# A change to a kernel

A Trainium2 kernel in raw Bass for eight cores. Each change is traced through the code before it is run; then its result is given, and at the end why.

## The inputs

From the reference program:

~~~python
kernel_name = 'mk_sandwich_d1_jaxref_1024_85deba'
def setup_inputs(seed: int = 0):
    np.random.seed(seed)
    _w = jnp.asarray
    def _L0_attn_setup():
        import jax, jax.numpy as jnp
        import numpy as np
        B, S, D = (4, 2048, 1024)
        KD, VD = (1024, 1024)
        key = jax.random.key(seed)
        ks = jax.random.split(key, 9)
        sc_in = 1.0 / np.sqrt(D)
        sc_v = 1.0 / np.sqrt(VD)
        return {'x': jax.random.normal(ks[0], (B, S, D), dtype=jnp.float32), 'Wq': jax.random.normal(ks[1], (KD, D), dtype=jnp.float32) * sc_in, 'bq': jax.random.normal(ks[2], (KD,), dtype=jnp.float32) * 0.01, 'Wk': jax.random.normal(ks[3], (KD, D), dtype=jnp.float32) * sc_in, 'bk': jax.random.normal(ks[4], (KD,), dtype=jnp.float32) * 0.01, 'Wv': jax.random.normal(ks[5], (VD, D), dtype=jnp.float32) * sc_in, 'bv': jax.random.normal(ks[6], (VD,), dtype=jnp.float32) * 0.01, 'Wo': jax.random.normal(ks[7], (D, VD), dtype=jnp.float32) * sc_v, 'bo': jax.random.normal(ks[8], (D,), dtype=jnp.float32) * 0.01}
    _L0_attn_in = _L0_attn_setup()
    def _L0_ffn_setup():
        import jax, jax.numpy as jnp
        import numpy as np
        INT4_QMAX = 7.0
        def simulate_quantize_int4(w):
            scale = jnp.max(jnp.abs(w)) / INT4_QMAX
            q = jnp.clip(jnp.round(w / scale), -8.0, 7.0)
            return q * scale
        key = jax.random.key(seed)
        k_x, k_w, k_bias, k_a, k_b = jax.random.split(key, 5)
        d_in, features, rank = (1024, 1024, 16)
        x = jax.random.normal(k_x, (4, 8192, d_in), dtype=jnp.float32)
        kernel = jax.random.normal(k_w, (d_in, features), dtype=jnp.float32)
        bias = jax.random.normal(k_bias, (features,), dtype=jnp.float32)
        a = jax.random.normal(k_a, (d_in, rank), dtype=jnp.float32) * (1.0 / np.sqrt(d_in))
        b = jax.random.normal(k_b, (rank, features), dtype=jnp.float32) * 0.01
        return {'x': x, 'kernel': kernel, 'bias': bias, 'a': a, 'b': b}
    _L0_ffn_in = _L0_ffn_setup()
    _d = {
        "L0_attn_x": _L0_attn_in["x"],
        "L0_attn_Wq": _L0_attn_in["Wq"],
        "L0_attn_bq": _L0_attn_in["bq"],
        "L0_attn_Wk": _L0_attn_in["Wk"],
        "L0_attn_bk": _L0_attn_in["bk"],
        "L0_attn_Wv": _L0_attn_in["Wv"],
        "L0_attn_bv": _L0_attn_in["bv"],
        "L0_attn_Wo": _L0_attn_in["Wo"],
        "L0_attn_bo": _L0_attn_in["bo"],
        "L0_ffn_kernel": _L0_ffn_in["kernel"],
        "L0_ffn_bias": _L0_ffn_in["bias"],
        "L0_ffn_a": _L0_ffn_in["a"],
        "L0_ffn_b": _L0_ffn_in["b"],
    }
    _x0 = _d["L0_attn_x"]
    _d["L0_attn_x"] = jax.random.normal(jax.random.fold_in(jax.random.key(seed), 1), (16, 4096, 1024), dtype=_x0.dtype)
    del _x0
    return _d
~~~

## The kernel

This version passes the check below. Parts that the changes do not touch are left out, as marked.

~~~python
import numpy as np
from contextlib import ExitStack
import concourse.bass as bass
import concourse.mybir as mybir
from concourse.bass_utils import run_bass_kernel_spmd
F32 = mybir.dt.float32
BF16 = mybir.dt.bfloat16
AF = mybir.ActivationFunctionType
ALU = mybir.AluOpType
AX = mybir.AxisListType
D = 1024
SEQ = 4096
NSEQ = 2
EPS = 1e-5
NEGBIG = -1.0e30
# ... lines 16 to 86 left out
BORD = [(0, t) for t in (19, 31, 10, 30, 0, 29, 11, 28, 1, 27, 12, 26, 2, 25, 13, 24, 3, 23, 14, 22, 4, 21, 9, 20, 5, 18, 8, 17,
# ... lines 88 to 99 left out
def pieces(i):
    n = BORD[i][1] + 1
    return [(0, n)] if n <= 12 else [(0, n // 2), (n // 2, n)]
NB = len(BORD)
NPC = [len(pieces(i)) for i in range(NB)]
CP = [sum(NPC[:i]) for i in range(NB + 1)]
NCH = [(t + 4) // 4 for _, t in BORD]
CS = [sum(NCH[:i]) for i in range(NB + 1)]
# ... lines 108 to 114 left out
        elif st[0] in ("N", "V"):
# ... lines 116 to 118 left out
PNUM = {k: n for n, k in enumerate(PUSE)}
def build_nc():
    nc = bass.Bass("TRN2", target_bir_lowering=False, dynamic_dma_scratch_size=1024)
    x_in = nc.dram_tensor("x", [NSEQ, SEQ, D], F32, kind="ExternalInput").ap()
# ... lines 123 to 132 stand in the diff
    h_scr = nc.dram_tensor("h_scr", [8, 128, 4096], BF16, kind="Internal").ap()
    v_scr = nc.dram_tensor("v_scr", [8, 128, 4096], BF16, kind="Internal").ap()
# ... lines 135 to 142 stand in the diff
            return ec(nc.sbuf_tensor(name, [parts, cols], dt))
        def over(name, cols, dt):
            with nc.sbuf_tensor(name, [128, cols], dt) as t:
                pass
            return t
        with nc.sbuf_tensor("wqb", [128, 8192], BF16) as wqb, nc.sbuf_tensor("wkb", [128, 8192], BF16) as wkb:
            pass
        with nc.sbuf_tensor("wvb", [128, 8192], BF16) as wvb, nc.sbuf_tensor("hP2", [128, 4096], BF16) as hP2:
            pass
        with nc.sbuf_tensor("under_xe", [128, 16384], BF16), nc.sbuf_tensor("xe", [128, 4096], F32) as xe:
            pass
        with nc.sbuf_tensor("fbst", [128, 1024], F32) as fbst:
            pass
        hT = sb("hT", 8 * 4096, BF16)
        wst = over("wst", 16384, F32)
        V = sb("V", 8 * 4096, BF16)
        woTb = over("woTb", 8192, BF16)
        W = sb("W", 8192, BF16)
        with nc.sbuf_tensor("M", [128, 8192], BF16) as M:
            with nc.sbuf_tensor("hP", [128, 4096], BF16) as hP, nc.sbuf_tensor("bkB", [128, 1024], BF16) as bkB, \
                    nc.sbuf_tensor("bvB", [128, 1024], BF16) as bvB, nc.sbuf_tensor("bqb", [128, 8], BF16) as bqb:
                pass
            with nc.sbuf_tensor("N", [128, 8192], BF16) as N, nc.sbuf_tensor("Gst", [128, 4096], BF16) as Gst, \
                    nc.sbuf_tensor("u", [128, 1024], F32) as u, nc.sbuf_tensor("h", [128, 3072], BF16) as h:
                pass
        SA = sb("SA", 4096, F32)
        P = sb("P", 4096, BF16)
        PT = sb("PT", 2 * 4096, BF16)
# ... lines 171 to 188 stand in the diff
        g0 = sb("g0", 9, F32)
# ... lines 190 to 196 stand in the diff
            with nc.psum_tensor(name, [128, 1024], BF16) as t:
                pass
            return t
# ... lines 200 to 203 left out
        X0 = ps("X0", 512, F32)
        O = ps("O", 1024, F32)
        with nc.psum_tensor("T2", [128, 1024], BF16) as T2, nc.psum_tensor("T3", [128, 1024], BF16) as T3:
            pass
        F = ps("F", 1024, F32)
        TP = (T0, T1, T2, T3, T0, T2, T3, T0)
        SR, PP = (S0, S1, S2), (O, F)
# ... lines 211 to 218 stand in the diff
            sem(n) for n in ("bias_d", "castq_d", "castk_d", "castv_d", "casto_d", "ones_d"))
        m_d, m_eva, m_evv, u_d, u_ev, gc_d, gc_ev, bo_d, bo_ev, n_d, n_ev = (
            sem(n) for n in ("m_d", "m_eva", "m_evv", "u_d", "u_ev", "gc_d", "gc_ev", "bo_d", "bo_ev", "n_d", "n_ev"))
        x_ld = [sem(f"x_ld{i}") for i in range(4)]
        tp_d, tp_eva, tp_evv, idb_d = sem("tp_d"), sem("tp_eva"), sem("tp_evv"), sem("idb_d")
        xe_ld = [sem(f"xe_ld{i}") for i in range(4)]
        a_bn, a_ag, a_ve, a_r, a_nb, h_d, c_d, c0_d = (
            sem(n) for n in ("a_bn", "a_ag", "a_ve", "a_r", "a_nb", "h_d", "c_d", "c0_d"))
        g_d, g_ev, v_d, v_ev = (sem(n) for n in ("g_d", "g_ev", "v_d", "v_ev"))
        dram_st = [sem(f"dram_st{i}") for i in range(4)]
        hs_st = [sem(f"hs_st{i}") for i in range(8)]
        vs_st = [sem(f"vs_st{i}") for i in range(8)]
        fm_d, fq_d, fs_d, fw_d, fz_d, fb4_d = (sem(n) for n in ("fm_d", "fq_d", "fs_d", "fw_d", "fz_d", "fb4_d"))
        gq_ld = [sem(f"gq_ld{i}") for i in range(3)]
        hl_ld = [sem(f"hl_ld{i}") for i in range(8)]
        vl_ld = [sem(f"vl_ld{i}") for i in range(8)]
        s_d, abs_d, mk_d, mx_d, mm_d, nm_d, exp_d, pv_d = (
# ... lines 236 to 247 stand in the diff
                e.wait_ge(m_evv, 7)
                return
            if num == 1:
                e.wait_ge(m_eva, 8)
                e.wait_ge(m_evv, 8)
# ... lines 253 to 259 stand in the diff
                e.wait_ge(n_ev, i + 1)
            else:
                e.wait_ge(v_ev, i + 1)
        def sA(n, lo, hi=None):
            b = (n % 4) * 24
            return stA[:, b + lo:b + (lo + 1 if hi is None else hi)]
        def sB(i, lo, hi=None):
            b = (i % 4) * 64
            return st[:, b + lo:b + (lo + 1 if hi is None else hi)]
        def xs(i):
            return xr[:, (i % 4) * 1024:(i % 4 + 1) * 1024]
        def xa(n):
            return xe[:, (n - 4) * 1024:(n - 3) * 1024] if 4 <= n < 8 else xs(n)
# ... lines 273 to 280 left out
        def part(i, j, hh):
            o = 1024 * (4 * i + 2 * j + hh)
            return wst[:, o:o + 1024]
# ... lines 284 to 289 left out
        def tensor_prog(t):
            def merge(k, c, hh):
                mm = t.matmul(out=MB[c % 4 + 4 * hh], lhsT=wqb[:, k * 1024 + c * 128:k * 1024 + (c + 1) * 128],
# ... lines 293 to 299 stand in the diff
                    merge(k, c, 0)
# ... lines 301 to 306 stand in the diff
                for c in range(4, 8):
                    if k == 0:
                        t.wait_ge(m_evv if c % 2 else m_eva, c // 2 - 1)
                    merge(k, c, 0)
            for c in range(4, 8):
                t.wait_ge(m_evv if c % 2 else m_eva, c // 2 + 1)
                for k in range(8):
# ... lines 314 to 320 stand in the diff
                    t.matmul(out=S0[:, c:c + 1], lhsT=wkb[:, k * 1024 + c * 128:k * 1024 + (c + 1) * 128],
                             rhs=bqb[:, k:k + 1], start=(k == 0), stop=(k == 7))
            for k in range(8):
                mm = t.matmul(out=S0[:, 8:9], lhsT=bkB[:, k * 128:(k + 1) * 128], rhs=bqb[:, k:k + 1],
# ... lines 325 to 339 stand in the diff
                if i + 1 < NB:
                    scores(t, i + 1)
# ... lines 342 to 352 left out
        def first_t(t, n):
            t.wait_ge(h_d, n + 1)
            if n == 0:
                t.wait_ge(idb_d, 1)
                t.wait_ge(m_evv, 6)
            elif n == 1:
                t.wait_ge(m_eva, 6)
            elif n < 4:
                t.wait_ge(m_eva, 8)
                t.wait_ge(m_evv, 8)
            else:
                tp_free(t, (0, 2, 3, 4)[n - 4])
            for dc in range(8):
                mm = t.transpose(out=TP[n][:, dc * 128:(dc + 1) * 128], in_=hs(n)[:, dc * 128:(dc + 1) * 128], identity=identb[:])
            mm.then_inc(tp_d, 1)
        def tensor_a(t, kind, a=0, c=0):
# ... lines 369 to 372 left out
            elif kind == "G":
# ... lines 374 to 392 left out
                for dc in range(8):
                    mm = t.matmul(out=SR[n % 3][:], lhsT=M[:, dc * 1024 + c * 128:dc * 1024 + (c + 1) * 128],
# ... lines 395 to 397 left out
            elif kind == "bo":
# ... lines 399 to 403 left out
                for hh in range(2):
                    for k in range(8):
                        mm = t.matmul(out=PP[num % 2][:, hh * 512:(hh + 1) * 512], lhsT=bvB[:, k * 128:(k + 1) * 128],
# ... lines 407 to 409 left out
            elif kind == "N":
# ... lines 411 to 413 left out
                for k in range(8):
                    for hh in range(2):
                        mm = t.matmul(out=PP[num % 2][:, hh * 512:(hh + 1) * 512],
# ... lines 417 to 420 left out
            elif kind == "V":
# ... lines 422 to 425 left out
                for dc in range(8):
                    if n == 0:
                        t.wait_ge(n_ev, dc + 1)
                    for hh in range(2):
                        mm = t.matmul(out=PP[num % 2][:, hh * 512:(hh + 1) * 512],
# ... lines 431 to 451 left out
        def scores(t, i):
            seq, tile = BORD[i]
            t.wait_ge(gq_ld[i % 3], 16 * (i // 3 + 1))
            for c in range(NCH[i]):
# ... lines 456 to 464 left out
                for dc in range(8):
                    mm = t.matmul(out=SR[(j + 2) % 3][:, 0:wd], lhsT=gq(i)[:, dc * 128:(dc + 1) * 128],
                                  rhs=hT[:, sl * 4096 + dc * 512:sl * 4096 + dc * 512 + wd],
                                  start=(dc == 0), stop=(dc == 7))
                mm.then_inc(s_d, 1)
        def values(t, i):
            seq, tile = BORD[i]
            if i == NB - 1:
                t.wait_ge(z_d, NB - 4)
# ... lines 474 to 477 left out
            for h0, h1 in ((0, 1), (1, 2)) if i == NB - 1 else ((0, 2),):
                for blk in range(tile + 1):
                    for p, (lo, hi) in enumerate(pieces(i)):
# ... lines 481 to 485 left out
                    for hh in range(h0, h1):
                        mm = t.matmul(out=values_pair(i)[:, hh * 512:(hh + 1) * 512],
# ... lines 488 to 490 left out
                mm.then_inc(pv_d, 1)
        def ffn(t, i):
# ... lines 493 to 504 stand in the diff
            elif i == NB - 3:
                t.wait_ge(x1_d, NB - 1)
            elif i == NB - 2:
                t.wait_ge(x1_d, NB)
            elif i == NB - 1:
                t.wait_ge(z_d, NB - 3)
            elif i:
                t.wait_ge(z_d, i)
# ... lines 513 to 516 left out
            for h0, h1 in ((0, 1), (1, 2)) if i == NB - 1 else ((0, 2),):
                for dc in range(8):
                    for hh in range(h0, h1):
                        t.matmul(out=ffn_bank(i, hh), lhsT=h2T[:, o + dc * 128:o + (dc + 1) * 128],
                                 rhs=W[:, dc * 1024 + hh * 512:dc * 1024 + (hh + 1) * 512], start=(dc == 0), stop=False)
                t.wait_ge(xa_ev, i + 1)
                for hh in range(h0, h1):
                    mm = t.matmul(out=ffn_bank(i, hh), lhsT=xaT[:, (i % 2) * 128:(i % 2 + 1) * 128],
                                  rhs=B4[:, hh * 512:(hh + 1) * 512], start=False, stop=True)
                mm.then_inc(ff_d, 1)
        def vector_prog(v):
# ... lines 528 to 544 stand in the diff
            m_evac_v(v, 3, 1)
            cast_q(v, 2, 1)
            cast_q(v, 3, 1)
            v.tensor_copy(out=identb[:], in_=identf[:]).then_inc(idb_d, 1)
# ... lines 549 to 553 left out
            stats(v, 2)
            stats(v, 3)
            m_evac_v(v, 7, 1)
# ... lines 557 to 574 stand in the diff
                    if first and here:
                        xa_evac(v, i - 2)
                    attn_out(v, i - 1)
                    if early and not first and here:
                        xa_evac(v, i - 2)
                    attn_out2(v, i - 1)
                if i + 1 < NB:
                    row_max(v, i + 1, i - 2 if here and not early else None)
# ... lines 583 to 593 left out
            xa_evac(v, NB - 1)
            ffn_sum(v, NB - 3)
            ffn_stats(v, NB - 2)
# ... lines 597 to 602 stand in the diff
            else:
                v.wait_ge(w_ld[2 * i], 16)
            for k in (2 * i, 2 * i + 1):
                v.tensor_copy(out=wqb[:, k * 1024 + 512 * hh:k * 1024 + 512 * hh + 512],
                              in_=part(i, 0, hh)[:, (k % 2) * 512:(k % 2) * 512 + 512]).then_inc(castq_d, 1)
# ... lines 608 to 612 left out
        def first_t_evac(e, n):
            e.wait_ge(tp_d, n + 1)
            g = AORD[n // 4][1]
            dst = hT[:, g * 4096:(g + 1) * 4096].rearrange("p (dc j) -> p dc j", dc=8)[:, :, (n % 4) * 128:(n % 4 + 1) * 128]
            src = TP[n].ap().rearrange("p (dc j) -> p dc j", dc=8)
            if n % 2:
                e.tensor_copy(out=dst, in_=src).then_inc(tp_evv, 1)
            else:
                e.activation(out=dst, in_=src, func=AF.Identity, scale=1.0).then_inc(tp_eva, 1)
        def stats(v, n):
            xt = xa(n)
# ... lines 624 to 629 left out
            v.bn_stats(out=sA(n, 0, 6), in_=xt[:, 0:512])
            v.bn_stats(out=sA(n, 6, 12), in_=xt[:, 512:1024]).then_inc(a_bn, 1)
            v.wait_ge(a_bn, n + 1)
            v.bn_aggr(out=sA(n, 12, 14), in_=sA(n, 0, 12)).then_inc(a_ag, 1)
        def vector_a(v, kind, a=0, c=0):
            if kind == "L":
                stats(v, a)
            elif kind == "PT" and a % 2:
                first_t_evac(v, a)
# ... lines 639 to 641 left out
                merge_cast(v, a, c)
            elif kind == "J":
                n = a
# ... lines 645 to 656 stand in the diff
                v.wait_ge(gc_ev, 1)
                v.tensor_add(out=cq[:, seq * 32 + tt:seq * 32 + tt + 1], in0=sA(n, 16), in1=g0[:, 8:9]).then_inc(c0_d, 1)
            elif kind == "bo":
                v.wait_ge(bo_d, 1)
                v.wait_ge(bo_ld, 16)
# ... lines 662 to 676 left out
            elif kind == "fkmax":
                v.wait_ge(w_ld[a], 48)
                v.tensor_reduce(out=fq[:, a:a + 1], in_=wst[:, a * 1024:(a + 1) * 1024], axis=AX.X, op=ALU.max,
                                apply_absolute_value=True).then_inc(fm_d, 1)
                if a == 0:
                    v.wait_ge(fm_d, 8)
                    v.tensor_reduce(out=fq[:, 8:9], in_=fq[:, 0:8], axis=AX.X, op=ALU.max).then_inc(fs_d, 1)
            elif kind == "Q" and a == 0:
                v.wait_ge(fq_d, 1)
                v.tensor_reduce(out=fq[0:1, 9:10], in_=X0[0:1, 0:128], axis=AX.X, op=ALU.max).then_inc(fs_d, 1)
# ... lines 687 to 691 left out
                v.tensor_scalar(out=fq[0:1, 13:14], in0=fq[0:1, 12:13], scalar1=fq[0:1, 12:13], scalar2=EPS,
                                op0=ALU.mult, op1=ALU.mult).then_inc(fs_d, 1)
            elif kind == "Q":
                v.wait_ge(fq_d, 2)
                v.tensor_copy(out=fq[:, 16:18], in_=X0[:, 128:130]).then_inc(fs_d, 1)
                v.wait_ge(fs_d, 6)
            elif kind == "ZB":
                v.wait_ge(fb_ld, 80)
                v.tensor_scalar_mul(out=B4[:], in0=fbst[:], scalar1=fq[:, 16:17]).then_inc(fb4_d, 1)
            elif kind == "Z":
                v.tensor_scalar(out=wst[:, a * 1024:(a + 1) * 1024], in0=wst[:, a * 1024:(a + 1) * 1024],
                                scalar1=fq[:, 16:17], scalar2=MAGIC, op0=ALU.mult, op1=ALU.add).then_inc(fz_d, 1)
                v.wait_ge(fz_d, 9 - a)
                v.tensor_scalar(out=W[:, a * 1024:(a + 1) * 1024], in0=wst[:, a * 1024:(a + 1) * 1024],
                                scalar1=MAGIC, scalar2=7.0, op0=ALU.subtract, op1=ALU.min).then_inc(fw_d, 1)
        def row_max(v, i, xa):
# ... lines 708 to 719 stand in the diff
            if NCH[i] > 1:
                v.reduce_max(out=sB(i, 53), in_=sB(i, 54, 54 + NCH[i]), axis=AX.X).then_inc(mm_d, 1)
                src = sB(i, 53)
            else:
                v.tensor_copy(out=sB(i, 53), in_=sB(i, 54)).then_inc(mm_d, 1)
                src = sB(i, 53)
            v.wait_ge(mm_d, i + 1)
            v.tensor_scalar_mul(out=sB(i, 62), in0=src, scalar1=-1.0).then_inc(nm_d, 1)
# ... lines 728 to 736 stand in the diff
            if i == NB - 1:
                v.wait_ge(pv_d, NB + 1)
            v.bn_stats(out=sB(i, 6, 12), in_=values_pair(i)[:, 512:1024]).then_inc(ob_d, 1)
            v.wait_ge(ob_d, i + 1)
            v.bn_aggr(out=sB(i, 12, 14), in_=sB(i, 0, 12)).then_inc(oa_d, 1)
        def attn_out(v, i):
            v.wait_ge(x_ld[i % 4], 16 * ((NA + i) // 4))
            v.wait_ge(or_d, i + 1)
            v.scalar_tensor_tensor(out=xs(i), in0=values_pair(i)[:], scalar=sB(i, 15), in1=xs(i), op0=ALU.mult,
                                   op1=ALU.add).then_inc(x1_d, 1)
        def attn_out2(v, i):
            v.wait_ge(x1_d, i + 1)
            v.bn_stats(out=sB(i, 20, 26), in_=xs(i)[:, 0:512])
            v.bn_stats(out=sB(i, 26, 32), in_=xs(i)[:, 512:1024]).then_inc(xb_d, 1)
            v.wait_ge(xb_d, i + 1)
            v.bn_aggr(out=sB(i, 32, 34), in_=sB(i, 20, 32)).then_inc(xg_d, 1)
        def ffn_stats(v, i):
            v.wait_ge(ff_d, i + 1)
            v.bn_stats(out=sB(i, 36, 42), in_=ffn_bank(i, 0))
            if i == NB - 1:
                v.wait_ge(ff_d, NB + 1)
            v.bn_stats(out=sB(i, 42, 48), in_=ffn_bank(i, 1)).then_inc(fb_d, 1)
            v.wait_ge(fb_d, i + 1)
            v.bn_aggr(out=sB(i, 48, 50), in_=sB(i, 36, 48)).then_inc(fg_d, 1)
        def ffn_sum(v, i):
            v.wait_ge(fr_d, i + 1)
            if i not in (NB - 4, NB - 1):
                v.scalar_tensor_tensor(out=xs(i), in0=(O if i == NB - 3 else F)[:], scalar=sB(i, 50), in1=xs(i), op0=ALU.mult,
                                       op1=ALU.add).then_inc(z_d, 1)
                return
# ... lines 767 to 786 stand in the diff
            for i in range(1, 4):
                cast_k(s, i, 1)
# ... lines 789 to 792 left out
            m_evac_s(s, 4, 1)
            ln1(s, 0)
# ... lines 795 to 802 stand in the diff
            s.wait_ge(v_d, NA)
            softmax(s, 0)
            for i in range(NB + 1):
                if i + 1 < NB:
                    for c in range(min(5, NCH[i + 1])):
                        scores_abs(s, i + 1, c)
                        if c == min(2, NCH[i + 1]) - 1 and i >= 3:
# ... lines 810 to 812 left out
                if 0 <= i - 1 < NB:
# ... lines 814 to 816 left out
                    s.activation(out=h2[:, ((i - 1) % 2) * 1024:((i - 1) % 2 + 1) * 1024], in_=xs(i - 1), func=AF.Identity,
                                 bias=sB(i - 1, 35), scale=sB(i - 1, 34)).then_inc(h2_d, 1)
                if 0 <= i + 1 < NB:
                    for c in range(5, NCH[i + 1]):
                        scores_abs(s, i + 1, c)
                    softmax(s, i + 1)
# ... lines 823 to 833 stand in the diff
            s.activation(out=xs(i), in_=xs(i), func=AF.Identity, bias=sB(i, 52), scale=1.0).then_inc(y_d, 1)
            seq, tile = BORD[i]
            s.wait_ge(y_d, i + 1)
            s.dma_start(out=y_out[seq, tile * 128:(tile + 1) * 128, :], in_=xs(i)).then_inc(dram_st[i % 4], 16)
        def reload(s, sl, values):
# ... lines 839 to 842 left out
            else:
                s.wait_ge(hs_st[7 - sl], 16)
# ... lines 845 to 851 stand in the diff
                s.activation(out=wkb[:, k * 1024 + 512 * hh:k * 1024 + 512 * hh + 512],
                             in_=part(i, 1, hh)[:, (k % 2) * 512:(k % 2) * 512 + 512], func=AF.Identity,
                             scale=1.0).then_inc(castk_d, 1)
        def m_evac_s(s, c, hh):
            s.wait_ge(m_d, m_done(c, hh))
            s.activation(out=m_part(c, hh), in_=MB[c % 4 + 4 * hh], func=AF.Identity, scale=1.0 / 32.0).then_inc(m_eva, 1)
        def ln1(s, n):
            s.wait_ge(a_nb, n + 1)
            if n == 4:
                s.wait_ge(gc_d, 1)
            if n >= 11:
                s.wait_ge(hx_tr[(n - 3) % 4], 16 * ((n - 3) // 4 - 1))
                s.wait_ge(c_d, JDONE[n - 3])
            s.activation(out=hs(n), in_=xa(n),
                         func=AF.Identity, bias=sA(n, 15), scale=sA(n, 14)).then_inc(h_d, 1)
        def scalar_a(s, kind, a=0, c=0):
            if kind == "H":
                ln1(s, a)
            elif kind == "PT" and a % 2 == 0:
                first_t_evac(s, a)
            elif kind == "S":
                for c in range(NCH[a]):
# ... lines 874 to 876 left out
            elif kind == "C" and c == 1 and a < 4:
                s.wait_ge(w_ld[2 * a + 1], 32 if 2 * a + 1 < 8 else 16)
                s.activation(out=woTb[:, a * 1024:(a + 1) * 1024], in_=wst[:, (2 * a + 1) * 1024:(2 * a + 2) * 1024],
                             func=AF.Identity, scale=1.0).then_inc(casto_d, 1)
            elif kind == "G":
# ... lines 882 to 886 left out
                dst = Gst[:, pr * 1024:(pr + 1) * 1024].rearrange("p (tl dc j) -> p tl dc j", tl=4, dc=2)[:, :, c % 2, :]
                s.activation(out=dst, in_=SR[n % 3].ap().rearrange("p (tl j) -> p tl j", tl=4), func=AF.Identity,
                             bias=g0[:, c:c + 1], scale=1.0).then_inc(g_ev, 1)
# ... lines 890 to 898 left out
            elif kind == "N":
# ... lines 900 to 903 left out
                s.activation(out=N[:, a * 1024:(a + 1) * 1024], in_=PP[PNUM["N", a] % 2][:], func=AF.Identity,
                             scale=1.0).then_inc(n_ev, 1)
        def scores_abs(s, i, c):
            seq, tile = BORD[i]
# ... lines 908 to 915 left out
            s.activation(out=SA[:, c * 512:c * 512 + wd], in_=SR[(j + 2) % 3][:, 0:wd], func=AF.Abs,
                         bias=cq[:, seq * 32 + tile:seq * 32 + tile + 1], scale=1.0).then_inc(abs_d, 1)
        def softmax(s, i):
            s.wait_ge(nm_d, i + 1)
            for p, (lo, hi) in enumerate(pieces(i)):
# ... lines 921 to 923 left out
                s.activation(out=P[:, lo * 128:hi * 128], in_=SA[:, lo * 128:hi * 128], func=AF.Exp, bias=sB(i, 62),
                             scale=1.0, accum_out=sB(i, (63, 17)[p])).then_inc(exp_d, 1)
        def sync_prog(sp):
            for i in range(4):
# ... lines 928 to 934 stand in the diff
                xa_load(sp, n)
            for step in ASTEPS:
# ... lines 937 to 949 left out
            for i in range(-1, NB + 2):
                if 0 <= i - 1 < NB:
                    j = i - 1
                    sp.wait_ge(h2_d, j + 1)
                    if j >= 2:
                        sp.wait_ge(ff_d, j - 1)
                    sp.dma_start(out=h2T[:, (j % 2) * 1024:(j % 2 + 1) * 1024].rearrange("p (c j) -> p c j", c=8),
                                 in_=h2[:, (j % 2) * 1024:(j % 2 + 1) * 1024], transpose=True).then_inc(h2_tr[j % 2], 16)
                if 0 <= i + 1 < NB:
# ... lines 959 to 966 left out
                    for p, (lo, hi) in enumerate(pieces(j)):
# ... lines 968 to 971 left out
                if 0 <= i - 3 and i + 1 < NB:
                    sp.wait_ge(dram_st[(i - 3) % 4], 16 * (len(AORD) + (i - 3) // 4 + 1))
# ... lines 974 to 980 stand in the diff
                sp.wait_ge(dram_st[k], 16 * (len(AORD) + NB // 4 + (k == 3)))
        def xa_load(sp, n):
# ... lines 983 to 987 left out
            sp.dma_start(out=xa(n), in_=x_in[seq, tt * 128:(tt + 1) * 128, :]).then_inc(ld, 16)
# ... lines 989 to 992 left out
        def merge_load(sp, k, j):
            if j == 0:
                sp.wait_ge(castq_d, 16)
            sp.wait_ge(castk_d, 16)
# ... lines 997 to 1005 stand in the diff
            seq, tile = BORD[i]
            sp.dma_start(out=xs(i), in_=x_in[seq, tile * 128:(tile + 1) * 128, :]).then_inc(x_ld[i % 4], 16)
        def stored(i):
            seq, tile = BORD[i]
            return AORD.index((seq, tile // 4)) + 1
        def g_load(sp, i):
            seq, tile = BORD[i]
            sp.dma_start(out=gq(i), in_=g_scr[seq, tile]).then_inc(gq_ld[i % 3], 16)
        def sync_a(sp, kind, a=0, c=0):
            if kind == "T":
# ... lines 1016 to 1030 left out
                dst = hT[:, g * 4096:(g + 1) * 4096].rearrange("p (dc j) -> p dc j", dc=8)[:, :, (n % 4) * 128:(n % 4 + 1) * 128]
                if n >= 12:
                    sp.wait_ge(hx_tr[n % 4], 16 * (n // 4 - 2))
                sp.dma_start(out=dst, in_=hs(n), transpose=True).then_inc(hx_tr[n % 4], 16)
# ... lines 1035 to 1041 left out
            elif kind == "BO":
                sp.dma_start(out=boT[:], in_=bo_h).then_inc(bo_ld, 16)
# ... lines 1044 to 1090 left out
        def attn_scale(g, i):
            g.wait_ge(exp_d, CP[i + 1])
            rowsum = sB(i, 63)
            if NPC[i] == 2:
                rowsum = sB(i, 18)
                g.tensor_add(out=rowsum, in0=sB(i, 63), in1=sB(i, 17)).then_inc(ol_d, 1)
                g.wait_ge(ol_d, CP[i + 1] - i - 1)
            g.tensor_scalar(out=sB(i, 14), in0=rowsum, scalar1=rowsum, scalar2=EPS, op0=ALU.mult,
                            op1=ALU.mult).then_inc(oe_d, 1)
            g.wait_ge(oe_d, i + 1)
            g.wait_ge(oa_d, i + 1)
            g.tensor_add(out=sB(i, 36), in0=sB(i, 13), in1=sB(i, 14)).then_inc(ov_d, 1)
            g.wait_ge(ov_d, i + 1)
            g.tensor_tensor(out=sB(i, 15), in0=sB(i, 36), in1=mhalf[:], op=ALU.pow).then_inc(or_d, 1)
            g.wait_ge(or_d, i + 1)
            g.tensor_scalar(out=sB(i, 16), in0=sB(i, 12), scalar1=sB(i, 15), scalar2=-1.0, op0=ALU.mult,
                            op1=ALU.mult).then_inc(om_d, 1)
            g.wait_ge(xg_d, i + 1)
            g.tensor_scalar_add(out=sB(i, 19), in0=sB(i, 33), scalar1=EPS).then_inc(xv_d, 1)
            g.wait_ge(xv_d, i + 1)
            g.tensor_tensor(out=sB(i, 34), in0=sB(i, 19), in1=mhalf[:], op=ALU.pow).then_inc(r2_d, 1)
            g.wait_ge(r2_d, i + 1)
            g.tensor_scalar(out=sB(i, 35), in0=sB(i, 32), scalar1=sB(i, 34), scalar2=-1.0, op0=ALU.mult,
                            op1=ALU.mult).then_inc(n2_d, 1)
        def ffn_scale(g, i):
            g.wait_ge(fg_d, i + 1)
            g.tensor_add(out=sB(i, 53), in0=sB(i, 49), in1=fq[:, 17:18]).then_inc(fv_d, 1)
            g.wait_ge(fv_d, i + 1)
            g.tensor_tensor(out=sB(i, 50), in0=sB(i, 53), in1=mhalf[:], op=ALU.pow).then_inc(fr_d, 1)
            g.wait_ge(fr_d, i + 1)
            g.tensor_scalar(out=sB(i, 51), in0=sB(i, 48), scalar1=sB(i, 50), scalar2=-1.0, op0=ALU.mult,
                            op1=ALU.mult).then_inc(fn_d, 1)
            g.wait_ge(fn_d, i + 1)
            g.tensor_add(out=sB(i, 52), in0=sB(i, 51), in1=sB(i, 16)).then_inc(cf_d, 1)
# ... lines 1125 to 1129 left out
    return nc
_CACHE = {}
def lay_out(inputs):
# ... lines 1133 to 1148 stand in the diff
    x = np.ascontiguousarray(np.asarray(inputs["L0_attn_x"], dtype=np.float32))
    base = lay_out(inputs)
    if "nc" not in _CACHE:
# ... lines 1152 to 1154 left out
    for c in range(8):
        m = dict(base)
        m["x"] = np.ascontiguousarray(x[2 * c:2 * c + 2])
        in_maps.append(m)
    res = run_bass_kernel_spmd(nc, in_maps, core_ids=list(range(8)))
    y = np.concatenate([r["y"] for r in res.results], axis=0)
    return y.reshape(16, SEQ, D)
# ... lines 1162 to 1164 left out
~~~

## The check

Each version is built for the chip and then run in the instruction-level simulator with its race detector on. The run must end, and the outputs must be finite and agree with the reference within bounds. A version can fail by a data race, a semaphore race, a deadlock, NaN or inf, wrong values, a read of memory that it has not written, or a refusal by the build. The simulator fills memory that was never written with NaN and refuses most reads of bytes that still belong to an earlier tile.

## Change 1, to the kernel above

~~~diff
--- before.py
+++ after.py
@@ -123,10 +123,9 @@
     w_h = {n: nc.dram_tensor(n, [D, D], F32, kind="ExternalInput").ap()
            for n in ("wv", "woT", "fk")}
     w_h.update({n: nc.dram_tensor(n, [2, 4, 128, 1024], F32, kind="ExternalInput").ap() for n in ("wq", "wk")})
-    bc_h = {n: nc.dram_tensor(n, [128, 8], F32, kind="ExternalInput").ap() for n in ("bq", "bk", "bv")}
     bo_h = nc.dram_tensor("bo", [128, D], F32, kind="ExternalInput").ap()
     fbias_h = nc.dram_tensor("fbias", [1, D], F32, kind="ExternalInput").ap()
-    fa_h = nc.dram_tensor("fa", [128, 128], F32, kind="ExternalInput").ap()
+    fab_h = nc.dram_tensor("fab", [128, 152], F32, kind="ExternalInput").ap()
     fb_h = nc.dram_tensor("fb", [16, D], F32, kind="ExternalInput").ap()
     y_out = nc.dram_tensor("y", [NSEQ, SEQ, D], F32, kind="ExternalOutput").ap()
     g_scr = nc.dram_tensor("g_scr", [NSEQ, 32, 128, 1024], BF16, kind="Internal").ap()
@@ -135,8 +134,8 @@
     ident_f_h = nc.inline_tensor(np.eye(128, dtype=np.float32), "ident_f").ap()
     qq = np.arange(128)[:, None]
     kk = np.arange(128)[None, :]
-    mask_h = nc.inline_tensor(np.where(kk <= qq, 0.0, NEGBIG).astype(np.float32), "mask_h").ap()
-    one16_h = nc.inline_tensor((np.arange(128)[:, None] == 16).astype(np.float32), "one16_h").ap()
+    mo_h = nc.inline_tensor(np.concatenate([np.where(kk <= qq, 0.0, NEGBIG), (qq // 32 == kk // 32) | (qq == 16), qq == 16],
+                                           axis=1).astype(np.float32), "mo_h").ap()
     with ExitStack() as ctx:
         ec = ctx.enter_context
         def sb(name, cols, dt, parts=128):
@@ -171,18 +170,20 @@
         h2 = sb("h2", 2 * 1024, BF16)
         h2T = sb("h2T", 2 * 1024, BF16)
         ec(nc.sbuf_tensor("gap", [128, 1024], BF16))
-        a_f = over("a_f", 128, F32)
         with nc.sbuf_tensor("junk", [128, 1024], BF16) as junk, nc.sbuf_tensor("boT", [128, 1024], F32) as boT:
             pass
         Gq = sb("Gq", 3 * 1024, BF16)
         xr = sb("xr", 4 * 1024, F32)
-        mask = sb("mask", 128, F32)
+        mo = sb("mo_s", 257, F32)
+        mask, bmask, one16 = mo[:, 0:128], mo[:, 128:256], mo[:, 256:257]
+        xq = sb("xq", 2 * 32, F32)
         a_bf = sb("a_bf", 256, BF16)
-        identf = over("identf", 128, F32)
+        with nc.sbuf_tensor("identf", [128, 128], F32) as identf, nc.sbuf_tensor("fab_s", [128, 152], F32) as fab:
+            pass
+        a_f, bcol = fab[:, 0:128], fab[:, 128:152]
         B4 = sb("B4", 1024, BF16)
         identb = over("identb", 128, BF16)
         xaT = sb("xaT", 256, BF16)
-        one16 = sb("one16", 1, F32)
         cq = sb("cq", 64, F32)
         st = sb("st", 4 * 64, F32)
         stA = sb("stA", 4 * 24, F32)
@@ -190,7 +191,6 @@
         fq = sb("fq", 32, F32)
         mhalf = sb("mhalf", 1, F32)
         onesf = sb("onesf", 128, F32, 1)
-        bcol = sb("bcol", 24, F32)
         def ps(name, cols, dt):
             return ec(nc.psum_tensor(name, [128, cols], dt))
         def bank_of_two_kinds(name):
@@ -211,8 +211,7 @@
         MB = (S0[:], S1[:], S2[:], X0[:], O[:, 0:512], O[:, 512:1024], F[:, 0:512], F[:, 512:1024])
         def sem(name):
             return ec(nc.semaphore(name))
-        cst_ld, fb_ld, bo_ld = sem("cst_ld"), sem("fb_ld"), sem("bo_ld")
-        kh_ld = [sem(f"kh_ld{i}") for i in range(4)]
+        cst_ld, bc_ld, fb_ld, bo_ld = (sem(n) for n in ("cst_ld", "bc_ld", "fb_ld", "bo_ld"))
         qh_ld = [sem(f"qh_ld{i}") for i in range(4)]
         w_ld = [sem(f"w_ld{i}") for i in range(16)]
         bias_d, castq_d, castk_d, castv_d, casto_d, ones_d = (
@@ -236,12 +235,12 @@
             sem(n) for n in ("s_d", "abs_d", "mk_d", "mx_d", "mm_d", "nm_d", "exp_d", "pv_d"))
         ob_d, oa_d, oe_d, or_d, om_d, x1_d, xb_d, xg_d, r2_d, n2_d = (
             sem(n) for n in ("ob_d", "oa_d", "oe_d", "or_d", "om_d", "x1_d", "xb_d", "xg_d", "r2_d", "n2_d"))
-        h2_d, xp_d, xa_ev, ff_d = (sem(n) for n in ("h2_d", "xp_d", "xa_ev", "ff_d"))
+        h2_d, xp_d, xq_d, xa_ev, ff_d = (sem(n) for n in ("h2_d", "xp_d", "xq_d", "xa_ev", "ff_d"))
         hx_tr = [sem(f"hx_tr{i}") for i in range(4)]
         h2_tr = [sem(f"h2_tr{i}") for i in range(2)]
         pt_tr = [[sem(f"pt_tr{i}{p}") for p in range(2)] for i in range(2)]
-        ol_d, ov_d, xv_d, fv_d, fb_d, fg_d, fr_d, fn_d, z_d, cf_d, y_d = (
-            sem(n) for n in ("ol_d", "ov_d", "xv_d", "fv_d", "fb_d", "fg_d", "fr_d", "fn_d", "z_d", "cf_d", "y_d"))
+        ol_d, ov_d, xv_d, fv_d, fb_d, fg_d, fr_d, fn_d, z_d, cf_d, y_d, yl_d = (
+            sem(n) for n in ("ol_d", "ov_d", "xv_d", "fv_d", "fb_d", "fg_d", "fr_d", "fn_d", "z_d", "cf_d", "y_d", "yl_d"))
         def pair_free(e, num):
             if num == 0:
                 e.wait_ge(m_eva, 7)
@@ -253,7 +252,7 @@
                 return
             kind, i = PUSE[num - 2]
             if kind == "u":
-                e.wait_ge(u_ev, 1)
+                e.wait_ge(u_ev, 2)
             elif kind == "bo":
                 e.wait_ge(bo_ev, 1)
             elif kind == "N":
@@ -293,7 +292,17 @@
                               rhs=wkb[:, k * 1024 + hh * 512:k * 1024 + (hh + 1) * 512], start=(k == 0), stop=(k == 7))
                 if k == 7:
                     mm.then_inc(m_d, 1)
+            def u_part(k, hh):
+                mm = t.matmul(out=O[:, 512:1024] if hh else F[:, 512:1024], lhsT=bkB[:, k * 128:(k + 1) * 128],
+                              rhs=wqb[:, k * 1024 + hh * 512:k * 1024 + (hh + 1) * 512], start=(k == 0), stop=(k == 7))
+                if k == 7:
+                    mm.then_inc(u_d, 1)
             for k in range(8):
+                if k in (4, 6):
+                    t.wait_ge(bias_d, 2)
+                    t.wait_ge(castq_d, 2 * k - 4)
+                    for kk in range(2 * k - 8, 2 * k - 4):
+                        u_part(kk, 0)
                 t.wait_ge(castq_d, k + 1)
                 t.wait_ge(castk_d, k + 1)
                 for c in range(4):
@@ -301,6 +310,8 @@
             for k in range(8):
                 t.wait_ge(castk_d, 9 + k)
                 for c in range(4):
+                    if k == 0 and c == 3:
+                        t.wait_ge(u_ev, 1)
                     merge(k, c, 1)
             for k in range(8):
                 t.wait_ge(castq_d, 9 + k)
@@ -314,7 +325,7 @@
                     merge(k, c, 1)
             first_t(t, 0)
             first_t(t, 1)
-            t.wait_ge(bias_d, 4)
+            t.wait_ge(bias_d, 5)
             t.wait_ge(m_eva, 5)
             for c in range(8):
                 for k in range(8):
@@ -325,15 +336,10 @@
                               start=(k == 0), stop=(k == 7))
             mm.then_inc(gc_d, 1)
             first_t(t, 2)
+            first_t(t, 3)
             pair_free(t, 0)
-            for hh in range(2):
-                if hh:
-                    first_t(t, 3)
-                for k in range(8):
-                    mm = t.matmul(out=O[:, hh * 512:(hh + 1) * 512], lhsT=bkB[:, k * 128:(k + 1) * 128],
-                                  rhs=wqb[:, k * 1024 + hh * 512:k * 1024 + (hh + 1) * 512],
-                                  start=(k == 0), stop=(k == 7))
-            mm.then_inc(u_d, 1)
+            for k in range(8):
+                u_part(k, 1)
             for step in ASTEPS:
                 tensor_a(t, *step)
             for i in range(NB):
@@ -493,12 +499,10 @@
             o = (i % 2) * 1024
             t.wait_ge(h2_tr[i % 2], 16 * (i // 2 + 1))
             if i:
-                t.wait_ge(xa_ev, i)
+                t.wait_ge(xq_d, i)
             for dc in range(8):
-                q = 32 * (dc % 4)
-                mm = t.matmul(out=X0[q:q + 32, 0:128], lhsT=a_bf[:, dc * 32:(dc + 1) * 32],
-                              rhs=h2T[:, o + dc * 128:o + (dc + 1) * 128], start=(dc < 4), stop=(dc >= 4),
-                              tile_position=(0, q))
+                mm = t.matmul(out=X0[:, 0:32], lhsT=h2T[:, o + dc * 128:o + (dc + 1) * 128],
+                              rhs=a_bf[:, dc * 32:(dc + 1) * 32], start=(dc == 0), stop=(dc == 7))
             mm.then_inc(xp_d, 1)
             if i == NB - 4:
                 t.wait_ge(abs_d, CS[NB])
@@ -528,17 +532,18 @@
             v.memset(a_bf[:], 0.0).then_inc(bias_d, 1)
             for i in range(4):
                 cast_q(v, i, 0)
+                if i == 1:
+                    v.wait_ge(bc_ld, 16)
+                    spread(v, bkB, 8).then_inc(bias_d, 1)
+            u_evac(v, 0)
             m_evac_v(v, 1, 0)
             m_evac_v(v, 3, 0)
-            v.wait_ge(cst_ld, 16 * 7)
+            v.wait_ge(cst_ld, 16 * 3)
             v.wait_ge(bias_d, 1)
             v.tensor_copy(out=a_bf.ap().rearrange("p (dc r) -> p dc r", r=32)[:, :, 0:16],
-                          in_=a_f.ap().rearrange("p (dc r) -> p dc r", r=16)).then_inc(bias_d, 1)
+                          in_=a_f.rearrange("p (dc r) -> p dc r", r=16)).then_inc(bias_d, 1)
             v.tensor_copy(out=bqb[:], in_=bcol[:, 0:8]).then_inc(bias_d, 1)
-            for dst, c0 in ((bkB, 8), (bvB, 16)):
-                r = v.tensor_copy(out=dst.ap().rearrange("p (k j) -> p k j", k=8),
-                                  in_=bcol[:, c0:c0 + 8].unsqueeze(2).to_broadcast([128, 8, 128]))
-            r.then_inc(bias_d, 1)
+            spread(v, bvB, 16).then_inc(bias_d, 1)
             cast_q(v, 0, 1)
             cast_q(v, 1, 1)
             m_evac_v(v, 1, 1)
@@ -557,18 +562,17 @@
             first_t_evac(v, 1)
             v.wait_ge(gc_d, 1)
             v.tensor_scalar_mul(out=g0[:], in0=S0[:, 0:9], scalar1=1.0 / 32.0).then_inc(gc_ev, 1)
+            first_t_evac(v, 3)
             stats(v, 4)
             stats(v, 5)
-            first_t_evac(v, 3)
+            u_evac(v, 1)
             stats(v, 6)
             stats(v, 7)
-            v.wait_ge(u_d, 1)
-            v.tensor_scalar_mul(out=u[:], in0=O[:], scalar1=1.0 / 32.0).then_inc(u_ev, 1)
             for step in ASTEPS:
                 vector_a(v, *step)
             for i in range(NB):
-                first = i + 1 >= NB or BORD[i + 1][1] < 2
-                early = first or NCH[i + 1] <= 3
+                first = i + 1 >= NB or BORD[i + 1][1] < 5
+                early = first or NCH[i + 1] <= (4 if BORD[i - 1][1] < 4 else 3)
                 here = i >= 2 and i < NB - 2
                 if 0 <= i - 1:
                     attn_stats(v, i - 1)
@@ -597,6 +601,13 @@
             ffn_stats(v, NB - 1)
             ffn_sum(v, NB - 2)
             ffn_sum(v, NB - 1)
+        def spread(v, dst, c0):
+            return v.tensor_copy(out=dst.ap().rearrange("p (k j) -> p k j", k=8),
+                                 in_=bcol[:, c0:c0 + 8].unsqueeze(2).to_broadcast([128, 8, 128]))
+        def u_evac(v, hh):
+            v.wait_ge(u_d, hh + 1)
+            v.tensor_scalar_mul(out=u[:, hh * 512:(hh + 1) * 512], in0=O[:, 512:1024] if hh else F[:, 512:1024],
+                                scalar1=1.0 / 32.0).then_inc(u_ev, 1)
         def cast_q(v, i, hh):
             if hh:
                 v.wait_ge(qh_ld[i], 16)
@@ -645,12 +656,12 @@
                 seq, g = AORD[n // 4]
                 tt = 4 * g + n % 4
                 v.wait_ge(h_d, n + 1)
-                v.wait_ge(u_ev, 1)
+                v.wait_ge(u_ev, 2)
                 if JDONE[n] > 1:
                     v.wait_ge(c_d, JDONE[n] - 1)
                     v.wait_ge(c0_d, JDONE[n] - 1)
                 else:
-                    v.wait_ge(bias_d, 4)
+                    v.wait_ge(bias_d, 5)
                 v.scalar_tensor_tensor(out=junk[:], in0=hs(n), scalar=1.0, in1=u[:],
                                        op0=ALU.mult, op1=ALU.mult, accum_out=sA(n, 16)).then_inc(c_d, 1)
                 v.wait_ge(c_d, JDONE[n])
@@ -708,12 +719,12 @@
             seq, tile = BORD[i]
             for c in range(NCH[i]):
                 wd = min(512, 128 * (tile + 1) - 512 * c)
-                if c == NCH[i] - 1 and xa is not None:
+                if c == NCH[i] - (1 if NCH[i] > 5 else 2) and xa is not None:
                     xa_evac(v, xa)
                 v.wait_ge(abs_d, CS[i] + c + 1)
                 if c == NCH[i] - 1:
                     dg = SA[:, tile * 128:(tile + 1) * 128]
-                    v.tensor_add(out=dg, in0=dg, in1=mask[:]).then_inc(mk_d, 1)
+                    v.tensor_add(out=dg, in0=dg, in1=mask).then_inc(mk_d, 1)
                     v.wait_ge(mk_d, i + 1)
                 v.reduce_max(out=sB(i, 54 + c), in_=SA[:, c * 512:c * 512 + wd], axis=AX.X).then_inc(mx_d, 1)
             v.wait_ge(mx_d, CS[i + 1])
@@ -728,9 +739,16 @@
         def xa_evac(v, i):
             v.wait_ge(xp_d, i + 1)
             if i >= 2:
+                v.wait_ge(xa_ev, i - 1)
+            xt = xq[:, (i % 2) * 32:(i % 2 + 1) * 32]
+            v.transpose(out=xt, in_=X0[:, 0:32]).then_inc(xq_d, 1)
+            v.wait_ge(xq_d, i + 1)
+            if i >= 2:
                 v.wait_ge(ff_d, i - 1)
-            v.tensor_scalar_add(out=xaT[:, (i % 2) * 128:(i % 2 + 1) * 128], in0=X0[:, 0:128],
-                                scalar1=one16[:]).then_inc(xa_ev, 1)
+            v.scalar_tensor_tensor(out=xaT[:, (i % 2) * 128:(i % 2 + 1) * 128].rearrange("p (b j) -> p b j", b=4),
+                                   in0=xt.unsqueeze(1).to_broadcast([128, 4, 32]), scalar=one16,
+                                   in1=bmask.rearrange("p (b j) -> p b j", b=4), op0=ALU.add,
+                                   op1=ALU.mult).then_inc(xa_ev, 1)
         def attn_stats(v, i):
             v.wait_ge(pv_d, i + 1)
             v.bn_stats(out=sB(i, 0, 6), in_=values_pair(i)[:, 0:512])
@@ -767,20 +785,25 @@
             for hh in range(2):
                 xh = xs(i)[:, hh * 512:(hh + 1) * 512]
                 r = v.scalar_tensor_tensor(out=xh, in0=ffn_bank(i, hh), scalar=sB(i, 50), in1=xh, op0=ALU.mult, op1=ALU.add)
-                if hh or i == NB - 1:
+                if i == NB - 1:
+                    r.then_inc(z_d, 1)
+                    v.wait_ge(z_d, NB + hh)
+                    v.wait_ge(cf_d, NB)
+                    v.tensor_scalar_add(out=xh, in0=xh, scalar1=sB(i, 52)).then_inc(yl_d, 1)
+                elif hh:
                     r.then_inc(z_d, 1)
         def ffn_out(v, i):
             ffn_stats(v, i)
             ffn_sum(v, i)
         def scalar_prog(s):
-            for dst, src in ((mask, mask_h), (a_f, fa_h), (one16, one16_h), (identf, ident_f_h)):
-                s.dma_start(out=dst[:], in_=src).then_inc(cst_ld, 16)
-            for i, n in enumerate(("bq", "bk", "bv")):
-                s.dma_start(out=bcol[:, 8 * i:8 * i + 8], in_=bc_h[n]).then_inc(cst_ld, 16)
+            s.dma_start(out=bcol, in_=fab_h[:, 128:152]).then_inc(bc_ld, 16)
             s.wait_ge(ones_d, 1)
             s.activation(out=fq[:, 31:32], in_=mhalf[:], func=AF.Identity, scale=1.0)
             for i in range(4):
                 cast_k(s, i, 0)
+                if i == 1:
+                    for dst, src in ((a_f, fab_h[:, 0:128]), (identf[:], ident_f_h), (mo[:], mo_h)):
+                        s.dma_start(out=dst, in_=src).then_inc(cst_ld, 16)
             cast_k(s, 0, 1)
             m_evac_s(s, 0, 0)
             m_evac_s(s, 2, 0)
@@ -795,8 +818,8 @@
             ln1(s, 1)
             m_evac_s(s, 6, 1)
             ln1(s, 2)
+            ln1(s, 3)
             first_t_evac(s, 0)
-            ln1(s, 3)
             first_t_evac(s, 2)
             for step in ASTEPS:
                 scalar_a(s, *step)
@@ -823,11 +846,6 @@
             finish_y(s, NB - 4)
             finish_y(s, NB - 3)
             finish_y(s, NB - 2)
-            s.wait_ge(cf_d, NB)
-            for hh in range(2):
-                xh = xs(NB - 1)[:, hh * 512:(hh + 1) * 512]
-                s.wait_ge(z_d, NB + hh)
-                s.activation(out=xh, in_=xh, func=AF.Identity, bias=sB(NB - 1, 52), scale=1.0).then_inc(y_d, 1)
         def finish_y(s, i):
             s.wait_ge(z_d, i + 1)
             s.wait_ge(cf_d, i + 1)
@@ -845,7 +863,7 @@
                 s.dma_start(out=hT[:, sl * 4096:(sl + 1) * 4096], in_=h_scr[7 - sl]).then_inc(hl_ld[sl], 16)
         def cast_k(s, i, hh):
             if hh:
-                s.wait_ge(kh_ld[i], 16)
+                s.wait_ge(w_ld[8 + i], 16)
             else:
                 s.wait_ge(w_ld[2 * i + 1], 16)
             for k in (2 * i, 2 * i + 1):
@@ -928,7 +946,7 @@
                 for j, wn in enumerate(("wq", "wk")):
                     sp.dma_start(out=part(i, j, 0), in_=w_h[wn][0, i]).then_inc(w_ld[2 * i + j], 16)
             for i in range(4):
-                sp.dma_start(out=part(i, 1, 1), in_=w_h["wk"][1, i]).then_inc(kh_ld[i], 16)
+                sp.dma_start(out=part(i, 1, 1), in_=w_h["wk"][1, i]).then_inc(w_ld[8 + i], 16)
             for i in range(4):
                 sp.dma_start(out=part(i, 0, 1), in_=w_h["wq"][1, i]).then_inc(qh_ld[i], 16)
             for n in range(8):
@@ -974,7 +992,7 @@
                     x_load(sp, i + 1)
             seq, tile = BORD[NB - 1]
             for hh in range(2):
-                sp.wait_ge(y_d, NB + hh)
+                sp.wait_ge(yl_d, hh + 1)
                 sp.dma_start(out=y_out[seq, tile * 128:(tile + 1) * 128, hh * 512:(hh + 1) * 512],
                              in_=xs(NB - 1)[:, hh * 512:(hh + 1) * 512]).then_inc(dram_st[3], 16)
             for k in range(4):
@@ -997,9 +1015,9 @@
             sp.dma_start(out=wst[:, (2 * k + j) * 1024:(2 * k + j + 1) * 1024],
                          in_=w_h["woT" if j else "wv"][k * 128:(k + 1) * 128, :]).then_inc(w_ld[2 * k + j], 16)
         def merge_cast(e, k, j):
-            e.wait_ge(w_ld[2 * k + j], 32 if 2 * k + j < 8 else 16)
+            e.wait_ge(w_ld[2 * k + j], 32 if 2 * k + j < 12 else 16)
             if j == 0:
-                e.wait_ge(u_d, 1)
+                e.wait_ge(u_d, 2)
             e.tensor_copy(out=(woTb if j else wvb)[:, k * 1024:(k + 1) * 1024],
                           in_=wst[:, (2 * k + j) * 1024:(2 * k + j + 1) * 1024]).then_inc(casto_d if j else castv_d, 1)
         def x_load(sp, i):
@@ -1133,16 +1151,16 @@
     def f32(name):
         return np.ascontiguousarray(np.asarray(inputs[name], dtype=np.float32))
     def cols(name):
-        return np.ascontiguousarray(f32(name).reshape(8, 128).T)
+        return f32(name).reshape(8, 128).T
     def halves(name):
         return np.ascontiguousarray(f32(name).reshape(4, 2, 128, 2, 512).transpose(3, 0, 2, 1, 4).reshape(2, 4, 128, 1024))
     return {
         "wq": halves("L0_attn_Wq"), "wk": halves("L0_attn_Wk"), "wv": f32("L0_attn_Wv"),
         "woT": np.ascontiguousarray(f32("L0_attn_Wo").T), "fk": f32("L0_ffn_kernel"),
-        "bq": cols("L0_attn_bq"), "bk": cols("L0_attn_bk"), "bv": cols("L0_attn_bv"),
         "bo": np.ascontiguousarray(np.broadcast_to(f32("L0_attn_bo"), (128, D))),
         "fbias": f32("L0_ffn_bias").reshape(1, D),
-        "fa": np.ascontiguousarray(f32("L0_ffn_a").reshape(8, 128, 16).transpose(1, 0, 2).reshape(128, 128)),
+        "fab": np.concatenate([f32("L0_ffn_a").reshape(8, 128, 16).transpose(1, 0, 2).reshape(128, 128),
+                               cols("L0_attn_bq"), cols("L0_attn_bk"), cols("L0_attn_bv")], axis=1),
         "fb": f32("L0_ffn_b"),
     }
 def kernel(**inputs):
~~~

### Trace

1. Inventory by hunk.
 - Inputs: `fab` [128,152] replaces `fa`, `bq`, `bk`, `bv`; `mo_h` [128,257] replaces mask and one16.
 - SBUF: `mo`, `xq` new; `identf` and `fab` overlay `B4`; `bcol`, `one16`, old `a_f` removed.
 - Semaphores: `bc_ld`, `xq_d`, `yl_d` new; `kh_ld` folded into `w_ld[8..11]`.
 - `pair_free`: `u_ev` 2.
 - Tensor: u split into two halves (`F[:,512:1024]`, `O[:,512:1024]`); `bias_d` 5; `first_t(3)` moved.
 - `ffn`: low-rank product as tokens x 32.
 - Vector: early `spread`, `u_evac`, new `first`/`early`, new `xa_evac`, final add moved from scalar.
 - Scalar: loads moved, `ln1(3)` earlier.
 - Sync: `yl_d`; Vector and GpSimd: `merge_cast` counts.

2. Space. Bytes per partition: hT and V 131072, W 16384, SA 16384, P 8192, PT 16384, h2 and h2T 8192, gap 2048, Gq 6144, xr 16384 make 221184. Then mo 1028, a_bf 512, xq 256, B4 2048, xaT 512, cq 256, st 1024, stA 384, g0 36, fq 128, mhalf 4, onesf 512 give 227884. With mo, g0 and mhalf rounded to 32 bytes: 227968. The Trainium skill's SBUF page gives 224 KiB active, 229376; less the 1024 scratch that the constructor names, 228352. About 384 bytes remain. It fits on the printed sizes; any small builder constants are not visible.

3. Overlay of `B4`. identf 512 plus fab 608 is 1120 of 2048 bytes, so the temporary lies inside `B4`. Its reads on Vector (`identb` copy, `a_f` copy, `bqb`, both `spread`s) precede `ZB`'s write of `B4` on that queue. Loads: `bcol` waits on `bc_ld` 16; the other three DMAs total 48, matching `v.wait_ge(cst_ld, 16 * 3)`.

4. `bias_d`: memset 1, bkB 2, a_bf 3, bqb 4, bvB 5, all Vector in order. The PE wait of 2 covers bkB, and 5 covers the rest, as does J's wait.

5. u, first half. At k=4 the PE waits for castq 2*4-4=4 and runs kk 0..3; at k=6 it waits for 8 and runs kk 4..7. Vector's four `cast_q(i,0)` give castq 8 without needing the PE. Does the bank collide? `F[:,512:1024]` is `MB[7]`; the first hh=0 loop uses MB 0..3. MB[7] is next written by c=3, hh=1, guarded by `t.wait_ge(u_ev, 1)`. `u_evac(v, 0)` stands before Vector's first M evacuation and needs only PE k=6, so there is no cycle.

6. Memory for early `u` and `bkB`. Past M: hP 0-8192, bkB 8192-10240, bvB to 12288, bqb to 12304; N 0-16384, Gst to 24576, u 24576-28672. The early u bytes touch none of the live bias tiles. N overwrites bkB only after N's matmuls, which follow the u parts on the in-order PE.

7. u, second half. `pair_free(t, 0)` requires m_eva 7 and m_evv 7. `O[:,512:1024]` is MB[5], evacuated by Vector for odd c; in the c=1,3 then 5,7 pattern (5,1) is the seventh Vector evacuation, which that count covers. u_d becomes 2, then `u_evac(v, 1)` makes u_ev 2. J and `pair_free` use 2. `merge_cast` with j=0, which overwrites wqb with wvb, waits for u_d 2.

8. `first_t(3)` needs h_d 4, hence `ln1(3)`, now before `first_t_evac(0)`. Vector has done `stats(3)` earlier, and hs(3) is its own quarter of hP. PE gc comes first, Vector's `gc_d` wait follows, then `first_t_evac(3)` waits for tp_d 4, which needs no later Vector work. T3 lies in F, u's second half in O: separate banks.

9. `w_ld[8..11]`. First increment by the wk second half, waited by `cast_k(i,1)` at 16. Second by `merge_load`, which does `sp.wait_ge(castk_d, 16)` before issue, so the two DMAs are ordered. `merge_cast` then wants 32 for index below 12. `fkmax` at 48 uses indices 0..7 only.

10. Low-rank values. PE gives X0[token, r], 32 columns, ranks 16..31 zero from the padded `a_bf`. The 32x32 block transpose yields xt[32b+r, j] = X0[32b+j, r]; the Trainium skill's Vector page describes exactly such independent blocks. Adding one16 sets row 16 to 1. bmask keeps column block b for partitions of quadrant b, and all of row 16. So xaT[32b+r, 32b+j] is token 32b+j rank r, and the bias row is 1 for every token. The earlier layout summed each rank over four quadrants' B4 rows; here each token uses one quadrant's copy. Five `fb_ld` loads fit four copies plus the bias row. Values agree.

11. Operand legality: one PSUM input for the transpose, 4-byte on both sides; the second instruction reads xq and bmask, both SBUF starting at partition 0, with a [128,1] scalar. Nothing here breaks a stated rule.

12. Ordering of xq, xaT and X0. Transpose i waits for xa_ev i-1, which is the read of slot i-2. The read waits for xq_d i+1. xaT overwrite waits for ff_d i-1. PE's X0 overwrite waits for xq_d i, enough because only the transpose reads X0.

13. Is any `xa_evac` lost by the index NCH-2? It is passed only when not `early`, so NCH is at least 4 and the index is at least 2; NCH above 5 keeps the last chunk. The three branches are exclusive, so each i gets one.

14. Does the wider `first` (tile below 5) cycle? `xa_evac(i-2)` needs ffn(i-2)'s X0 group: h2 of i-2 (scalar round i-1), xq_d i-2, and PE reaching it after scores(i+1). scores need abs by scalar, which needs row_max(i) of Vector's previous round. X0's product precedes the z_d wait. The one unknown is whether the PE's left-out lines put values(i), which may need attn_out(i-1), before ffn(i-2); the printed lines show no such cycle, and the `first` branch already took this order for tile below 2.

15. Tail. z_d is NB-1 after the others; the halves give NB and NB+1, matching `NB + hh`. cf_d NB comes from GpSimd after fg_d NB, issued before this by `ffn_stats`. yl_d 1 and 2 feed the two stores. y_d now ends at NB-1, and `finish_y` asks at most that. dram_st totals are unchanged.

16. Weighing: no fault follows from the printed lines. Riskiest new access is u's first half in MB[7], closed by `t.wait_ge(u_ev, 1)`; residual doubt is the tight SBUF total and the unseen PE order of step 14. The forecast is a pass.

Verdict before the run: it passes the check (chance of passing: 82 in 100).

### Result

The version passed the check.

## Why change 1 passed

A near version failed with a semaphore race:

~~~text
SemaphoreRace: DVE (I-13541) increments semaphore 253:y_d from 63 to 64 and is not ordered after Activation (I-15783)'s wait for it >= 61, which can be met by Activation (I-15782) (incremented it to 61) and also by this update: on hardware the wait may pass after either.
~~~

From that version to this one:

~~~diff
--- before.py
+++ after.py
@@ -240,6 +240,6 @@
         h2_tr = [sem(f"h2_tr{i}") for i in range(2)]
         pt_tr = [[sem(f"pt_tr{i}{p}") for p in range(2)] for i in range(2)]
-        ol_d, ov_d, xv_d, fv_d, fb_d, fg_d, fr_d, fn_d, z_d, cf_d, y_d = (
-            sem(n) for n in ("ol_d", "ov_d", "xv_d", "fv_d", "fb_d", "fg_d", "fr_d", "fn_d", "z_d", "cf_d", "y_d"))
+        ol_d, ov_d, xv_d, fv_d, fb_d, fg_d, fr_d, fn_d, z_d, cf_d, y_d, yl_d = (
+            sem(n) for n in ("ol_d", "ov_d", "xv_d", "fv_d", "fb_d", "fg_d", "fr_d", "fn_d", "z_d", "cf_d", "y_d", "yl_d"))
         def pair_free(e, num):
             if num == 0:
@@ -790,5 +790,5 @@
                     v.wait_ge(z_d, NB + hh)
                     v.wait_ge(cf_d, NB)
-                    v.tensor_scalar_add(out=xh, in0=xh, scalar1=sB(i, 52)).then_inc(y_d, 1)
+                    v.tensor_scalar_add(out=xh, in0=xh, scalar1=sB(i, 52)).then_inc(yl_d, 1)
                 elif hh:
                     r.then_inc(z_d, 1)
@@ -993,5 +993,5 @@
             seq, tile = BORD[NB - 1]
             for hh in range(2):
-                sp.wait_ge(y_d, NB + hh)
+                sp.wait_ge(yl_d, hh + 1)
                 sp.dma_start(out=y_out[seq, tile * 128:(tile + 1) * 128, hh * 512:(hh + 1) * 512],
                              in_=xs(NB - 1)[:, hh * 512:(hh + 1) * 512]).then_inc(dram_st[3], 16)
~~~

The easiest place to break was the final add for the last tile, moved from the scalar queue to Vector. The output stage now has two producers: `finish_y` on scalar still does `.then_inc(y_d, 1)` and waits `s.wait_ge(y_d, i + 1)`, while Vector finishes tile NB-1.

The line that keeps this right is `scalar1=sB(i, 52)).then_inc(yl_d, 1)`, with its reader `sp.wait_ge(yl_d, hh + 1)`. Vector alone raises `yl_d`, so its values 1 and 2 mean only the two halves, and `y_d` stays scalar's own count.

The near version raised `y_d` from Vector and waited `y_d` at `NB + hh`. Its message shows the DVE taking `y_d` from 63 to 64, unordered after Activation's wait for at least 61, which Activation's own increment to 61 should meet. Vector's add waits `z_d` at `NB + hh` and `cf_d` at NB, and neither is signalled by `finish_y`. An early Vector increment could therefore stand in for a scalar one, and the wait before a `y_out` store could pass too soon. The rule, from the message: a wait must not be one that an increment from another engine can also meet when that increment is ordered neither after the wait nor after the increments the wait counts.

On a chip. No chip run of this version is shown, and a pass in the simulator leaves that open.

The trace in hindsight. The forecast was right. Step 15 reaches the decisive place: "yl_d 1 and 2 feed the two stores. y_d now ends at NB-1, and `finish_y` asks at most that." That count is true, but the step does not say that a shared `y_d` with Vector increments would race; it closes the risk by counts alone, and step 16 ranks u's first half in MB[7] as riskiest instead. Two doubts are settled by the pass for the checker: step 2's tight SBUF total builds, and step 14's PE order, which rested on left-out lines, has no deadlock.

To carry over. When the last trip of a loop's final step moves to another engine, check that it does not raise the semaphore the first engine still counts and waits on, unless its increments are ordered after those waits or after the increments those waits count; a semaphore of its own, as here, removes the question.
